# Six rounds of edge-conditioned message passing with GRU node updates

A Trainium2 kernel in raw Bass, and a series of changes to it. Each change is traced through the code, then its result is given.

The kernel normalises the node features, forms a first hidden state, and then runs six steps over 806 tiles of 128 edges, in 31 trips of two 13-tile batches each. In a trip, Pool gathers most source rows into `xg[u]` by DMA, while the tensor engine fetches the three tiles of `PE_TILES` by one-hot products with `h_parts`, and the vector engine masks and reduces them into `xg`. The vector engine spreads the rows over seven destination slots into `xm`, the tensor and scalar engines run the edge network and the per-slot sums, and a carry joins a node that crosses a tile border. Slot rows go to DRAM and are gathered per node into `agg` for a GRU update. Every crossing between engines, and every reuse of a buffer on one engine, is ordered by counting semaphores such as `xs_made`, `xm_ready`, `cand_made` and `batch_order`.

## The inputs

The reference program's inputs, by name, type and shape:

~~~text
x: float32 [3125, 32]
src: int32 [103125]
dst: int32 [103125]
edge_attr_32: float32 [103125, 32]
L0_gnn_lin0_w: float32 [32, 32]
L0_gnn_lin0_b: float32 [32]
L0_gnn_en1_w: float32 [128, 32]
L0_gnn_en1_b: float32 [128]
L0_gnn_en2_w: float32 [1024, 128]
L0_gnn_en2_b: float32 [1024]
L0_gnn_conv_bias: float32 [32]
L0_gnn_gru_wih: float32 [96, 32]
L0_gnn_gru_whh: float32 [96, 32]
L0_gnn_gru_bih: float32 [96]
L0_gnn_gru_bhh: float32 [96]
~~~

## The kernel

This version passes the check below.

~~~python
from contextlib import ExitStack
import numpy as np
import concourse.bass as bass
from concourse import mybir
F32 = mybir.dt.float32
BF16 = mybir.dt.bfloat16
I32 = mybir.dt.int32
ALU = mybir.AluOpType
ACT = mybir.ActivationFunctionType
AX = mybir.AxisListType
P = 128
N = 3125
E = 103125
D = 32
K = 128
STEPS = 6
LN_EPS = 1e-5
TILES = -(-E // P)
TB = 13
BATCHES = TILES // TB
ITERS = BATCHES // 2
HALF = 6
SLOTS = 7
TC = SLOTS * D
ROWS = TB * SLOTS
ROWS2 = 2 * ROWS
ZERO = BATCHES * ROWS
UNITS = -(-TB // 2)
G_BANKS = 3
EH_GROUPS = ((0, 4), (4, 7), (7, 10), (10, 13))
PE_TILES = ((0, 12), (1, 11), (1, 12))
NPE = len(PE_TILES)
DMA_TILES = [[t for t in range(TB) if (u, t) not in PE_TILES] for u in range(2)]
CH = -(-N // P)
NPAD = CH * P
GROUP = 4
GROUPS = -(-CH // GROUP)
LO_CH = 13
SLOT_FILL = ZERO // (TB * P // D) * (TB * P // D)
assert BATCHES * TB == TILES and ITERS * 2 == BATCHES and ITERS > CH
def chunks(g):
    return slice(g * GROUP, min(CH, g * GROUP + GROUP))
def group_size(g):
    return min(CH, g * GROUP + GROUP) - g * GROUP
def half_tiles(h):
    return slice(0, HALF) if h == 0 else slice(HALF, TB)
def dma_tiles(u, h):
    return [t for t in DMA_TILES[u] if (t >= HALF) == bool(h)]
def g_bank_wait(u, q):
    if q >= G_BANKS:
        return q - G_BANKS + 1
    if u == 0:
        return None
    return max(p for p in range(UNITS) if p % G_BANKS == q % G_BANKS) - UNITS + 1
def build(nc, x, src_t, src_pe_t, src_pe, dst_t, next_t, ends, attr_t, w1, w2, b2, w_gru, w_lin, conv_b, fold, out):
    with ExitStack() as ctx:
        def sb(name, shape, dt=F32):
            return ctx.enter_context(nc.sbuf_tensor(name, shape, dt))
        def bank(name):
            return ctx.enter_context(nc.psum_tensor(name, [P, 512], F32))
        def sem(name):
            return ctx.enter_context(nc.semaphore(name))
        table = nc.dram_tensor("node_table", (NPAD + 1, D), F32, kind="Internal").ap()
        slot_rows = nc.dram_tensor("slot_rows", (ZERO + 1, D), F32, kind="Internal").ap()
        lo_rows = nc.dram_tensor("lo_rows", (NPE * (ITERS + 1), P), BF16, kind="Internal").ap()
        w1_sb = sb("w1_sb", [P, K])
        w2_sb = sb("w2_sb", [K, D, D])
        b2_sb = sb("b2_sb", [P, D])
        fold_sb = sb("fold_sb", [P, D])
        w_gru_sb = sb("w_gru_sb", [2 * D + 2, 4 * D])
        w_lin_sb = sb("w_lin_sb", [2 * D + 2, D])
        conv_row = sb("conv_row", [1, D])
        conv_sb = sb("conv_sb", [P, D])
        ident = sb("ident", [P, P])
        ones_row = sb("ones_row", [1, P])
        zeros = sb("zeros", [1, D])
        eps = sb("eps", [P, 1])
        iota_i = sb("iota_i", [P, TILES], I32)
        iota_f = sb("iota_f", [P, TILES])
        part_i = sb("part_i", [P, 1], I32)
        part_f = sb("part_f", [P, 1])
        src_sb = sb("src_sb", [P, TILES + 2 * TB], I32)
        src_pe_t_sb = sb("src_pe_t_sb", [P, NPE * (ITERS + 1)], I32)
        src_pe_sb = sb("src_pe_sb", [NPE * (ITERS + 1), P], I32)
        chunk_f = sb("chunk_f", [P, NPE * (ITERS + 1)])
        lo_sb = sb("lo_sb", [NPE * (ITERS + 1), P], BF16)
        dst_i = sb("dst_i", [P, TILES], I32)
        nxt_i = sb("nxt_i", [P, TILES], I32)
        ends_i = sb("ends_i", [1, 2 * TILES], I32)
        ends_f = sb("ends_f", [1, 2 * TILES])
        dst_f = sb("dst_f", [P, TILES])
        junk = sb("junk", [P, TILES])
        first_b = sb("first_b", [P, TILES])
        last_b = sb("last_b", [P, TILES])
        carry_slot = sb("carry_slot", [P, TILES])
        mask = sb("mask", [P, TILES * SLOTS])
        node_i = sb("node_i", [P, CH], I32)
        node_f = sb("node_f", [P, CH])
        tile_a = sb("tile_a", [P, CH])
        tile_b = sb("tile_b", [P, CH])
        first_of_b = sb("first_of_b", [P, CH])
        iters_f = sb("iters_f", [P, CH])
        iters_needed = sb("iters_needed", [P, CH], I32)
        row_idx = sb("row_idx", [P, CH], I32)
        x_sb = sb("x_sb", [P, CH, D])
        mh = sb("mh", [P, CH, 2 * D])
        mh_t = sb("mh_t", [2 * D + 2, CH * P])
        h_parts = sb("h_parts", [P, 3, CH, D], BF16)
        agg = sb("agg", [P, CH, D])
        gates = sb("gates", [P, CH, 2 * D])
        cand = sb("cand", [P, CH, D])
        cand2 = sb("cand2", [P, CH, D])
        t0 = sb("t0", [P, CH])
        t1 = sb("t1", [P, CH])
        var = sb("var", [P, CH])
        std = sb("std", [P, CH])
        idx_now = [sb(f"idx_now{u}", [P, TB], I32) for u in range(2)]
        xg = [sb(f"xg{u}", [P, TB, D]) for u in range(2)]
        mask_now = [sb(f"mask_now{u}", [P, TB, SLOTS]) for u in range(2)]
        xm = [sb(f"xm{u}", [P, TB, D, SLOTS]) for u in range(2)]
        attr = [sb(f"attr{u}", [P, TB * P]) for u in range(2)]
        eh = [sb(f"eh{u}", [P, TB * K]) for u in range(2)]
        g_sb = sb("g_sb", [K, D, 2 * TB, SLOTS])
        xs_t = sb("xs_t", [P, ROWS2])
        sum_t = sb("sum_t", [P, 2 * TB, SLOTS])
        carry_mask = sb("carry_mask", [P, 2 * TB, SLOTS])
        carried = sb("carried", [P, 2 * TB, SLOTS])
        carry = sb("carry", [P, 2 * TB + 1])
        slot_sb = sb("slot_sb", [ROWS, 2, D])
        lo_now = sb("lo_now", [P, NPE * P], BF16)
        pick = sb("pick", [P, NPE * P], BF16)
        chunk_mask = sb("chunk_mask", [P, NPE, CH])
        kept = sb("kept", [P, D, CH])
        eh_ps = [bank(f"eh_ps{i}") for i in range(2)]
        g_ps = [bank(f"g_ps{i}") for i in range(G_BANKS)]
        cand_ps = [bank(f"cand_ps{i}") for i in range(2)]
        slot_bank = bank("slot_bank")
        sum_ps = slot_bank[:, 0:ROWS2]
        xs_ps = slot_bank[0:D, 192:192 + ROWS2]
        slot_ps = slot_bank[0:ROWS, 384:384 + 2 * D]
        t_ps = g_ps[0:2]
        node_ps = [g_ps[2], cand_ps[0]]
        x_zero = sem("x_zero")
        x_in = sem("x_in")
        src_in = sem("src_in")
        src_pe_in = sem("src_pe_in")
        edges_in = sem("edges_in")
        weights_in = sem("weights_in")
        zeroed = sem("zeroed")
        consts = sem("consts")
        consts_dve = sem("consts_dve")
        dve_order = sem("dve_order")
        prep_order = sem("prep_order")
        batch_order = sem("batch_order")
        ends_ready = sem("ends_ready")
        ends_made = sem("ends_made")
        var_ready = sem("var_ready")
        std_ready = sem("std_ready")
        lo_ready = sem("lo_ready")
        lo_out = sem("lo_out")
        lo_in = sem("lo_in")
        pick_ready = sem("pick_ready")
        cand_made = sem("cand_made")
        cand_read = sem("cand_read")
        rows_ready = sem("rows_ready")
        idx_staged = sem("idx_staged")
        gathered = [[sem(f"gathered{u}{h}") for h in range(2)] for u in range(2)]
        xm_ready = sem("xm_ready")
        attr_in = [sem(f"attr_in{u}") for u in range(2)]
        eh_made = sem("eh_made")
        eh_ready = sem("eh_ready")
        g_made = sem("g_made")
        g_ready = sem("g_ready")
        xs_made = sem("xs_made")
        xs_ready = sem("xs_ready")
        sum_made = sem("sum_made")
        sum_ready = sem("sum_ready")
        sum_carried = sem("sum_carried")
        slot_made = sem("slot_made")
        slot_copied = sem("slot_copied")
        slot_out = sem("slot_out")
        slot_zero = sem("slot_zero")
        agg_in = [sem(f"agg_in{g}") for g in range(GROUPS)]
        m_ready = sem("m_ready")
        mh_made = sem("mh_made")
        mht_ready = sem("mht_ready")
        node_made = sem("node_made")
        rz_ready = sem("rz_ready")
        pre_ready = sem("pre_ready")
        n_ready = sem("n_ready")
        h_ready = sem("h_ready")
        parts_ready = sem("parts_ready")
        table_out = sem("table_out")
        y_ready = sem("y_ready")
        out_done = sem("out_done")
        pool_passed = sem("pool_passed")
        pe_passed = sem("pe_passed")
        full = (N // P) * P
        block = ctx.enter_context(nc.Block())
        def node_io(dram, tile):
            return ((dram[0:full, :].rearrange("(c p) d -> p c d", p=P), tile[:, 0:CH - 1, :]),
                    (dram[full:N, :], tile[0:N - full, CH - 1, :]))
        @block.sync
        def _(sp):
            sp.wait_ge(x_zero, 1)
            for rows, place in node_io(x, x_sb):
                sp.dma_start(place, rows).then_inc(x_in, 16)
            sp.dma_start(w_lin_sb[:, :], w_lin).then_inc(weights_in, 16)
            sp.dma_start(src_sb[:, :], src_t).then_inc(src_in, 16)
            sp.dma_start(ends_i[:, :], ends).then_inc(edges_in, 16)
            sp.dma_start(dst_i[:, :], dst_t).then_inc(edges_in, 16)
            sp.dma_start(nxt_i[:, :], next_t).then_inc(edges_in, 16)
            sp.dma_start(src_pe_t_sb[:, :], src_pe_t).then_inc(src_pe_in, 16)
            sp.dma_start(src_pe_sb[:, :], src_pe).then_inc(src_pe_in, 16)
            for place, rows in ((w1_sb[:, :], w1), (w2_sb[:, :, :], w2), (b2_sb[:, :], b2), (w_gru_sb[:, :], w_gru),
                                (conv_row[:, :], conv_b), (fold_sb[:, :], fold)):
                sp.dma_start(place, rows).then_inc(weights_in, 16)
            sp.wait_ge(zeroed, 3)
            sp.dma_start(table[NPAD:NPAD + 1, :], zeros[:, :]).then_inc(table_out, 16)
            sp.wait_ge(slot_zero, 1)
            sp.dma_start(attr[0][0:D + 1, :], attr_t[:, 0:TB * P]).then_inc(attr_in[0], 16)
            node_rows = table[0:NPAD, :].rearrange("(c p) d -> p c d", p=P)
            for g in range(GROUPS):
                sp.wait_ge(h_ready, g + 1)
                sp.dma_start(node_rows[:, chunks(g), :], mh[:, chunks(g), D:2 * D]).then_inc(table_out, 16)
            sp.wait_ge(lo_ready, 1)
            sp.dma_start(lo_rows, lo_sb[:, :]).then_inc(lo_out, 16)
            sp.wait_ge(lo_out, 16)
            sp.dma_start(lo_now[:, :], lo_rows[0:NPE, :].rearrange("t e -> (t e)").partition_broadcast(P))\
              .then_inc(lo_in, 16)
            with sp.Fori(0, STEPS) as s:
                with sp.Fori(0, ITERS) as j:
                    for u in range(2):
                        n = s * BATCHES + j * 2 + u
                        sp.wait_ge(eh_made, n * 4 + 4)
                        sp.dma_start(attr[1 - u][0:D + 1, :], attr_t[:, bass.ds((j * 2 + u + 1) * (TB * P), TB * P)])\
                          .then_inc(attr_in[1 - u], 16)
                        if u == 0:
                            sp.wait_ge(pick_ready, s * ITERS + j + 1)
                            sp.dma_start(lo_now[:, :], lo_rows[bass.ds((j + 1) * NPE, NPE), :]
                                         .rearrange("t e -> (t e)").partition_broadcast(P)).then_inc(lo_in, 16)
                for g in range(GROUPS):
                    sp.wait_ge(h_ready, (s + 1) * GROUPS + (g + 1))
                    sp.dma_start(node_rows[:, chunks(g), :], mh[:, chunks(g), D:2 * D]).then_inc(table_out, 16)
            sp.wait_ge(y_ready, 1)
            for rows, place in node_io(out, agg):
                sp.dma_start(rows, place).then_inc(out_done, 16)
            sp.wait_ge(out_done, 32)
            sp.wait_ge(table_out, 16 * ((STEPS + 1) * GROUPS + 1))
            sp.wait_ge(attr_in[0], 16 * (STEPS * ITERS + 1))
            sp.wait_ge(attr_in[1], 16 * STEPS * ITERS)
            sp.wait_ge(lo_in, 16 * (STEPS * ITERS + 1))
        @block.gpsimd
        def _(pool):
            pool.memset(x_sb[:, :, :], 0.0).then_inc(x_zero, 1)
            pool.memset(ident[:, :], 0.0).then_inc(consts, 1)
            pool.wait_ge(consts, 1)
            pool.affine_select(out=ident[:, :], in_=ident[:, :], compare_op=ALU.not_equal, fill=1.0, base=0,
                               pattern=[[-1, P]], channel_multiplier=1).then_inc(consts, 1)
            pool.memset(zeros[:, :], 0.0).then_inc(zeroed, 1)
            for u in range(2):
                pool.memset(attr[u][:, :], 0.0).then_inc(zeroed, 1)
            pool.iota(node_i[:, :], pattern=[[P, CH]], base=0, channel_multiplier=1).then_inc(consts, 1)
            pool.iota(iota_i[:, :], pattern=[[1, TILES]], base=0, channel_multiplier=0).then_inc(consts, 1)
            pool.iota(part_i[:, :], pattern=[[0, 1]], base=0, channel_multiplier=1).then_inc(consts, 1)
            def step(s, needed=None):
                pool.wait_ge(table_out, s * (16 * GROUPS) + 16 * (GROUPS + 1))
                pool.sem_inc(pool_passed, 1)
                with pool.Fori(0, ITERS) as j:
                    for u in range(2):
                        n = s * BATCHES + j * 2 + u
                        pool.wait_ge(xs_made, n + 1)
                        pool.wait_ge(idx_staged, n + 1)
                        pool.sem_inc(pool_passed, 1)
                        for t in DMA_TILES[u]:
                            pool.indirect_dma_start(
                                xg[u][:, t, :], None, table,
                                bass.IndirectOffsetOnAxis(ap=idx_now[u][:, t:t + 1], axis=0))\
                                .then_inc(gathered[u][int(t >= HALF)], 16)
                if needed is None:
                    pool.wait_ge(rows_ready, 1)
                    needed = [pool.value_load(iters_needed[P - 1:P, chunks(g).stop - 1:chunks(g).stop],
                                              min_val=0, max_val=ITERS) for g in range(GROUPS)]
                for g in range(GROUPS):
                    pool.wait_ge(slot_out, (s * ITERS + needed[g]) * 16 + 48)
                    pool.sem_inc(pool_passed, 1)
                    for c in range(chunks(g).start, chunks(g).stop):
                        pool.indirect_dma_start(
                            agg[:, c, :], None, slot_rows,
                            bass.IndirectOffsetOnAxis(ap=row_idx[:, c:c + 1], axis=0)).then_inc(agg_in[g], 16)
                return needed
            needed = step(0)
            with pool.Fori(1, STEPS) as s:
                step(s, needed)
        @block.scalar
        def _(act):
            act.sem_inc(slot_copied, 1)
            act.wait_ge(zeroed, 3)
            act.dma_start(slot_rows[ZERO:ZERO + 1, :], zeros[:, :]).then_inc(slot_out, 16)
            act.dma_start(slot_rows[0:SLOT_FILL, :].rearrange("(p a) d -> p (a d)", a=TB * P // D),
                          attr[1][0:SLOT_FILL * D // (TB * P), :]).then_inc(slot_out, 16)
            act.dma_start(slot_rows[SLOT_FILL:ZERO, :].rearrange("r d -> (r d)").unsqueeze(0),
                          attr[1][0:1, 0:(ZERO - SLOT_FILL) * D]).then_inc(slot_out, 16)
            act.wait_ge(slot_out, 48)
            act.sem_inc(slot_zero, 1)
            act.wait_ge(var_ready, 1)
            nc.scalar.activation(std[:, :], var[:, :], ACT.Sqrt, bias=eps[:, :], scale=1.0 / D).then_inc(std_ready, 1)
            def transposed(g, done):
                act.wait_ge(mh_made, done + (g + 1))
                w = group_size(g) * P
                nc.scalar.copy(mh_t[0:2 * D, g * GROUP * P:g * GROUP * P + w], t_ps[g % 2][0:2 * D, 0:w])\
                    .then_inc(mht_ready, 1)
            for g in range(GROUPS):
                transposed(g, 0)
                act.wait_ge(node_made, g + 1)
                nc.scalar.activation(mh[:, chunks(g), D:2 * D],
                                     node_ps[g % 2][:, :].rearrange("p (c f) -> p c f", f=4 * D)[:, 0:group_size(g), 0:D],
                                     ACT.Relu).then_inc(h_ready, 1)
            def relu(n, v, groups):
                for g in groups:
                    a, b = EH_GROUPS[g]
                    act.wait_ge(eh_made, n * 4 + (4 + g + 1))
                    nc.scalar.activation(eh[v][:, a * K:b * K], eh_ps[g % 2][:, 0:(b - a) * K], ACT.Relu)\
                        .then_inc(eh_ready, 1)
            def g_out(n, u):
                for q in range(UNITS):
                    k = min(2, TB - 2 * q)
                    t = u * TB + 2 * q
                    act.wait_ge(g_made, n * UNITS + (q + 1))
                    nc.scalar.copy(g_sb[:, :, t:t + k, :],
                                   g_ps[q % G_BANKS][:, 0:k * TC].rearrange("k (t i r) -> k i t r", i=D, r=SLOTS))\
                        .then_inc(g_ready, 1)
            relu(0, 0, range(4))
            with act.Fori(0, STEPS) as s:
                with act.Fori(0, ITERS) as j:
                    n = s * BATCHES + j * 2
                    m = s * ITERS + j
                    relu(n + 1, 1, range(4))
                    g_out(n, 0)
                    relu(n + 2, 0, (0,))
                    g_out(n + 1, 1)
                    relu(n + 2, 0, (1,))
                    act.wait_ge(sum_made, m + 1)
                    nc.scalar.copy(sum_t[:, :, :].rearrange("p t r -> p (t r)"), sum_ps).then_inc(sum_ready, 1)
                    relu(n + 2, 0, (2, 3))
                    act.wait_ge(slot_made, m + 1)
                    act.wait_ge(slot_out, m * 16 + 48)
                    nc.scalar.copy(slot_sb[:, :, :].rearrange("p u d -> p (u d)"), slot_ps).then_inc(slot_copied, 1)
                    act.wait_ge(slot_copied, m + 2)
                    act.dma_start(slot_rows[bass.ds(j * ROWS2, ROWS2), :].rearrange("(u p) d -> p u d", u=2),
                                  slot_sb[:, :, :]).then_inc(slot_out, 16)
                for g in range(GROUPS):
                    transposed(g, (s + 1) * GROUPS)
                    act.wait_ge(node_made, (s + 1) * GROUPS + (g + 1))
                    gp = node_ps[g % 2][:, :].rearrange("p (c f) -> p c f", f=4 * D)
                    nc.scalar.activation(gates[:, chunks(g), :], gp[:, 0:group_size(g), 0:2 * D], ACT.Sigmoid)\
                        .then_inc(rz_ready, 1)
                    act.wait_ge(pre_ready, s * GROUPS + (g + 1))
                    nc.scalar.activation(cand2[:, chunks(g), :], cand[:, chunks(g), :], ACT.Tanh).then_inc(n_ready, 1)
            act.wait_ge(slot_out, 16 * (STEPS * ITERS + 3))
        @block.vector
        def _(dve):
            def chain(semaphore):
                count = [0]
                def link(ins, base=0):
                    count[0] += 1
                    ins.then_inc(semaphore, 1)
                    dve.wait_ge(semaphore, base + count[0])
                return link, count
            link, links = chain(dve_order)
            nc.vector.memset(ones_row[:, :], 1.0).then_inc(consts_dve, 1)
            nc.vector.memset(eps[:, :], LN_EPS).then_inc(consts_dve, 1)
            nc.vector.memset(mh_t[2 * D:2 * D + 2, :], 1.0).then_inc(consts_dve, 1)
            nc.vector.memset(mh[:, :, D:2 * D], 0.0).then_inc(consts_dve, 1)
            def over_d(a):
                return a[:, :].unsqueeze(2).broadcast_to([P, CH, D])
            dve.wait_ge(x_in, 32)
            link(nc.vector.reduce_sum(t0[:, :], x_sb[:, :, :], AX.X))
            link(nc.vector.tensor_scalar(t0[:, :], t0[:, :], 1.0 / D, None, ALU.mult))
            link(nc.vector.tensor_tensor(cand[:, :, :], x_sb[:, :, :], over_d(t0), ALU.subtract))
            link(nc.vector.tensor_tensor(cand2[:, :, :], cand[:, :, :], cand[:, :, :], ALU.mult))
            nc.vector.reduce_sum(var[:, :], cand2[:, :, :], AX.X).then_inc(var_ready, 1)
            dve.wait_ge(std_ready, 1)
            link(nc.vector.reciprocal(t1[:, :], std[:, :]))
            link(nc.vector.tensor_tensor(cand2[:, :, :], cand[:, :, :], over_d(t1), ALU.mult))
            nc.vector.tensor_scalar_max(mh[:, :, 0:D], cand2[:, :, :], 0.0).then_inc(m_ready, GROUPS)
            dve.wait_ge(src_in, 16)
            for u in range(2):
                nc.vector.tensor_copy(idx_now[u][:, :], src_sb[:, u * TB:(u + 1) * TB]).then_inc(idx_staged, 1)
            dve.wait_ge(edges_in, 48)
            nc.vector.tensor_copy(ends_f[:, :], ends_i[:, :]).then_inc(ends_ready, 1)
            dve.wait_ge(src_pe_in, 32)
            link(nc.vector.tensor_single_scalar(src_pe_sb[:, :], src_pe_sb[:, :], P - 1, ALU.bitwise_and))
            nc.vector.tensor_copy(lo_sb[:, :], src_pe_sb[:, :]).then_inc(lo_ready, 1)
            link(nc.vector.tensor_single_scalar(src_pe_t_sb[:, :], src_pe_t_sb[:, :], P.bit_length() - 1,
                                                ALU.logical_shift_right))
            link(nc.vector.tensor_copy(chunk_f[:, :], src_pe_t_sb[:, :]))
            dve.wait_ge(consts, 5)
            nc.vector.tensor_copy(iota_f[:, :], iota_i[:, :])
            nc.vector.tensor_copy(part_f[:, :], part_i[:, :])
            nc.vector.tensor_copy(node_f[:, :], node_i[:, :])
            nc.vector.tensor_copy(junk[:, :], nxt_i[:, :])
            nc.vector.memset(xs_t[:, :], 0.0)
            nc.vector.memset(carry[:, 0:1], 0.0)
            link(nc.vector.tensor_copy(dst_f[:, :], dst_i[:, :]))
            dve.wait_ge(ends_made, 1)
            half = TILES // 2
            for i, (row, a) in enumerate(((first_b, 0), (first_b, half), (last_b, 0), (last_b, half))):
                nc.vector.tensor_copy(row[:, a:a + half], (g_ps + cand_ps)[i][:, 0:half])
            link(nc.vector.tensor_copy(conv_sb[:, :], slot_bank[:, 0:D]))
            link(nc.vector.tensor_tensor(dst_f[:, :], dst_f[:, :], first_b[:, :], ALU.subtract))
            mask_tr = mask[:, :].rearrange("p (t r) -> p t r", r=SLOTS)
            for r in range(SLOTS):
                nc.vector.tensor_single_scalar(mask_tr[:, :, r], dst_f[:, :], float(r), ALU.is_equal)
            link(nc.vector.memset(carry_slot[:, TILES - 1:TILES], -1.0))
            link(nc.vector.tensor_tensor(junk[:, :], last_b[:, :], first_b[:, :], ALU.subtract))
            link(nc.vector.tensor_scalar(junk[:, :], junk[:, :], 1.0, None, ALU.add))
            link(nc.vector.tensor_tensor(carry_slot[:, 0:TILES - 1], first_b[:, 1:TILES], last_b[:, 0:TILES - 1],
                                         ALU.is_equal))
            link(nc.vector.tensor_tensor(carry_slot[:, 0:TILES - 1], carry_slot[:, 0:TILES - 1],
                                         junk[:, 0:TILES - 1], ALU.mult))
            link(nc.vector.tensor_scalar(carry_slot[:, 0:TILES - 1], carry_slot[:, 0:TILES - 1], -1.0, None, ALU.add))
            def split(g, base=0):
                h = mh[:, chunks(g), D:2 * D]
                a, b, c = (h_parts[:, i, chunks(g), :] for i in range(3))
                rest = cand[:, chunks(g), :]
                link(nc.vector.tensor_copy(a, h), base)
                link(nc.vector.tensor_tensor(rest, h, a, ALU.subtract), base)
                link(nc.vector.tensor_copy(b, rest), base)
                nc.vector.tensor_tensor(c, rest, b, ALU.subtract).then_inc(parts_ready, 1)
            for g in range(GROUPS):
                dve.wait_ge(h_ready, g + 1)
                split(g)
            def picks(w, m):
                dve.wait_ge(lo_in, m * 16 + 16)
                nc.vector.tensor_scalar(pick[:, :], lo_now[:, :], part_f[:, :], None, ALU.is_equal)\
                    .then_inc(pick_ready, 1)
                link_b(nc.vector.tensor_tensor(
                    chunk_mask[:, :, :], iota_f[:, 0:CH].unsqueeze(1).broadcast_to([P, NPE, CH]),
                    chunk_f[:, w].unsqueeze(2).broadcast_to([P, NPE, CH]), ALU.is_equal), b_base[0])
            link_b, links_b = chain(batch_order)
            b_base = [0]
            picks(slice(0, NPE), 0)
            first_links = links_b[0]
            per_iter = 10
            def iteration(s, j):
                m = s * ITERS + j
                links_b[0] = first_links
                base = m * per_iter
                b_base[0] = base
                def spread(u, h):
                    ts = half_tiles(h)
                    k = ts.stop - ts.start
                    nc.vector.tensor_tensor(
                        xm[u][:, ts, :, :], xg[u][:, ts, :].unsqueeze(3).broadcast_to([P, k, D, SLOTS]),
                        mask_now[u][:, ts, :].unsqueeze(2).broadcast_to([P, k, D, SLOTS]),
                        ALU.mult).then_inc(xm_ready, 1)
                def wait_gathered(u, h):
                    k = 16 * len(dma_tiles(u, h))
                    dve.wait_ge(gathered[u][h], m * k + k)
                def fetch(w):
                    u, t = PE_TILES[w]
                    dve.wait_ge(cand_made, m * NPE + (w + 1))
                    for i, cs in enumerate((slice(0, LO_CH), slice(LO_CH, CH))):
                        k = cs.stop - cs.start
                        ins = nc.vector.tensor_tensor(
                            kept[:, :, cs], cand_ps[i][:, 0:k * D].rearrange("p (c i) -> p i c", i=D),
                            chunk_mask[:, w, cs].unsqueeze(1).broadcast_to([P, D, k]), ALU.mult)
                        if i == 1:
                            ins.then_inc(cand_read, 1)
                            dve.wait_ge(cand_read, m * NPE + (w + 1))
                    link_b(nc.vector.reduce_sum(xg[u][:, t, :], kept[:, :, :], AX.X), base)
                def stage_masks(u):
                    link_b(nc.vector.tensor_copy(mask_now[u][:, :, :].rearrange("p t r -> p (t r)"),
                                                 mask[:, bass.ds((j * 2 + u) * ROWS, ROWS)]), base)
                def stage_idx(u):
                    nc.vector.tensor_copy(idx_now[u][:, :], src_sb[:, bass.ds((j * 2 + u + 2) * TB, TB)])\
                        .then_inc(idx_staged, 1)
                def xs_out(u, n):
                    dve.wait_ge(xs_made, n + 3)
                    nc.vector.tensor_copy(xs_t[0:D, u * ROWS:(u + 1) * ROWS], xs_ps[:, u * ROWS:(u + 1) * ROWS])\
                        .then_inc(xs_ready, 1)
                n = s * BATCHES + j * 2
                dve.wait_ge(xs_made, n + 1)
                stage_masks(0)
                wait_gathered(0, 0)
                spread(0, 0)
                fetch(0)
                wait_gathered(0, 1)
                spread(0, 1)
                stage_idx(0)
                fetch(1)
                dve.wait_ge(xs_made, n + 2)
                stage_masks(1)
                link_b(nc.vector.tensor_tensor(
                    carry_mask[:, :, :], iota_f[:, 0:SLOTS].unsqueeze(1).broadcast_to([P, 2 * TB, SLOTS]),
                    carry_slot[:, bass.ds(j * (2 * TB), 2 * TB)].unsqueeze(2).broadcast_to([P, 2 * TB, SLOTS]),
                    ALU.is_equal), base)
                xs_out(0, n)
                fetch(2)
                wait_gathered(1, 0)
                spread(1, 0)
                wait_gathered(1, 1)
                spread(1, 1)
                stage_idx(1)
                picks_next(m, j)
                xs_out(1, n + 1)
                dve.wait_ge(sum_ready, m + 1)
                link_b(nc.vector.tensor_tensor(carried[:, :, :], sum_t[:, :, :], carry_mask[:, :, :], ALU.mult), base)
                link_b(nc.vector.reduce_sum(carry[:, 1:2 * TB + 1], carried[:, :, :], AX.X), base)
                nc.vector.tensor_tensor(sum_t[:, :, 0], sum_t[:, :, 0], carry[:, 0:2 * TB], ALU.add)\
                    .then_inc(sum_carried, 1)
                dve.wait_ge(sum_carried, m + 1)
                link_b(nc.vector.tensor_copy(carry[:, 0:1], carry[:, 2 * TB:2 * TB + 1]), base)
                assert links_b[0] - first_links == per_iter, links_b[0] - first_links
            def picks_next(m, j):
                picks(bass.ds((j + 1) * NPE, NPE), m + 1)
            def update(s):
                base = s * per_step
                for g in range(GROUPS + 1):
                    if g < GROUPS:
                        k = group_size(g)
                        dve.wait_ge(agg_in[g], s * (16 * k) + 16 * k)
                        a = agg[:, chunks(g), :]
                        link(nc.vector.tensor_tensor(a, a, conv_sb[:, :].unsqueeze(1).broadcast_to([P, k, D]),
                                                     ALU.add), base)
                        nc.vector.tensor_scalar_max(mh[:, chunks(g), 0:D], a, 0.0).then_inc(m_ready, 1)
                    if g > 0:
                        q = g - 1
                        k = group_size(q)
                        c1, c2 = cand[:, chunks(q), :], cand2[:, chunks(q), :]
                        dve.wait_ge(rz_ready, s * GROUPS + (q + 1))
                        gp = node_ps[q % 2][:, :].rearrange("p (c f) -> p c f", f=4 * D)
                        link(nc.vector.tensor_tensor(c1, gates[:, chunks(q), 0:D], gp[:, 0:k, 3 * D:4 * D],
                                                     ALU.mult), base)
                        nc.vector.tensor_tensor(c1, c1, gp[:, 0:k, 2 * D:3 * D], ALU.add).then_inc(pre_ready, 1)
                        dve.wait_ge(n_ready, s * GROUPS + (q + 1))
                        link(nc.vector.tensor_tensor(c1, mh[:, chunks(q), D:2 * D], c2, ALU.subtract), base)
                        link(nc.vector.tensor_tensor(c1, c1, gates[:, chunks(q), D:2 * D], ALU.mult), base)
                        nc.vector.tensor_tensor(mh[:, chunks(q), D:2 * D], c1, c2, ALU.add).then_inc(h_ready, 1)
                        dve.wait_ge(h_ready, (s + 1) * GROUPS + (q + 1))
                        split(q, base)
            link_p, links_p = chain(prep_order)
            per_chunk = 4
            def find_rows(c):
                one = bass.ds(c, 1)
                node = node_f[:, one]
                links_p[0] = 0
                base = c * per_chunk
                link_p(nc.vector.tensor_scalar(junk[:, :], last_b[:, :], node, 0.0, ALU.is_lt, ALU.add,
                                               accum_out=tile_a[:, one]), base)
                link_p(nc.vector.tensor_scalar(junk[:, 0:ITERS], first_b[:, 0:TILES:2 * TB], node, 0.0, ALU.is_le,
                                               ALU.add, accum_out=iters_f[:, one]), base)
                link_p(nc.vector.tensor_scalar(junk[:, :], first_b[:, :], node, -1.0, ALU.is_le, ALU.add,
                                               accum_out=tile_b[:, one]), base)
                link_p(nc.vector.scalar_tensor_tensor(junk[:, :], iota_f[:, :], tile_b[:, one], first_b[:, :],
                                                      ALU.is_equal, ALU.mult, accum_out=first_of_b[:, one]), base)
            before = links[0]
            with dve.Fori(0, CH) as j:
                find_rows(j)
                iteration(0, j)
            with dve.Fori(CH, ITERS) as j:
                iteration(0, j)
            nc.vector.tensor_copy(iters_needed[:, :], iters_f[:, :])
            link(nc.vector.tensor_tensor(t0[:, :], tile_b[:, :], tile_a[:, :], ALU.subtract))
            link(nc.vector.tensor_tensor(t1[:, :], node_f[:, :], first_of_b[:, :], ALU.subtract))
            link(nc.vector.scalar_tensor_tensor(t1[:, :], tile_b[:, :], float(SLOTS), t1[:, :], ALU.mult, ALU.add))
            link(nc.vector.tensor_scalar(t1[:, :], t1[:, :], float(-ZERO), None, ALU.add))
            link(nc.vector.scalar_tensor_tensor(t1[:, :], t0[:, :], 0.0, t1[:, :], ALU.is_ge, ALU.mult))
            link(nc.vector.tensor_scalar(t1[:, :], t1[:, :], float(ZERO), 0.0, ALU.add, ALU.max))
            link(nc.vector.tensor_scalar(t1[:, :], t1[:, :], float(ZERO), None, ALU.min))
            nc.vector.tensor_copy(row_idx[:, :], t1[:, :]).then_inc(rows_ready, 1)
            before = links[0]
            per_step = 0
            update(0)
            per_step = links[0] - before
            with dve.Fori(1, STEPS) as s:
                with dve.Fori(0, ITERS) as j:
                    iteration(s, j)
                links[0] = before
                update(s)
            dve.wait_ge(h_ready, (STEPS + 1) * GROUPS)
            nc.vector.tensor_tensor(agg[:, :, :], x_sb[:, :, :], mh[:, :, D:2 * D], ALU.add).then_inc(y_ready, 1)
        @block.tensor
        def _(pe):
            pe.sem_inc(xs_made, 2)
            pe.sem_inc(eh_made, 4)
            def node_products(g, done, w_sb, m_done):
                pe.wait_ge(m_ready, m_done)
                pe.sem_inc(pe_passed, 1)
                for i in range(group_size(g)):
                    last = nc.tensor.transpose(t_ps[g % 2][0:2 * D, i * P:(i + 1) * P], mh[:, g * GROUP + i, :],
                                               ident[:, :])
                last.then_inc(mh_made, 1)
                pe.wait_ge(mht_ready, done + (g + 1))
                for i in range(group_size(g)):
                    c = g * GROUP + i
                    last = nc.tensor.matmul(node_ps[g % 2][:, i * 4 * D:i * 4 * D + w_sb.shape[1]],
                                            mh_t[:, c * P:(c + 1) * P], w_sb[:, :], start=True, stop=True)
                last.then_inc(node_made, 1)
            pe.wait_ge(consts, 2)
            pe.wait_ge(consts_dve, 4)
            pe.wait_ge(weights_in, 112)
            for g in range(GROUPS):
                if g >= 2:
                    pe.wait_ge(h_ready, g - 1)
                node_products(g, 0, w_lin_sb, GROUPS)
            pe.wait_ge(h_ready, GROUPS)
            pe.wait_ge(ends_ready, 1)
            half = TILES // 2
            for i in range(4):
                nc.tensor.matmul((g_ps + cand_ps)[i][:, 0:half], ones_row[:, :], ends_f[:, i * half:(i + 1) * half],
                                 start=True, stop=True)
            nc.tensor.matmul(slot_bank[:, 0:D], ones_row[:, :], conv_row[:, :], start=True, stop=True)\
                .then_inc(ends_made, 1)
            def edge_network(n, v, groups, first=False):
                for g in groups:
                    a, b = EH_GROUPS[g]
                    if not (first and g < 2):
                        pe.wait_ge(eh_ready, n * 4 + (g - 1))
                    for t in range(a, b):
                        last = nc.tensor.matmul(eh_ps[g % 2][:, (t - a) * K:(t - a + 1) * K],
                                                attr[v][:, t * P:(t + 1) * P], w1_sb[:, :], start=True, stop=True)
                    last.then_inc(eh_made, 1)
            def fetch(m, w):
                if w == 0:
                    pe.wait_ge(pick_ready, m + 1)
                else:
                    pe.wait_ge(cand_read, m * NPE + w)
                for i, cs in enumerate((slice(0, LO_CH), slice(LO_CH, CH))):
                    for part in range(3):
                        last = nc.tensor.matmul(cand_ps[i][:, 0:(cs.stop - cs.start) * D], pick[:, w * P:(w + 1) * P],
                                                h_parts[:, part, cs, :].rearrange("p c i -> p (c i)"),
                                                start=(part == 0), stop=(part == 2))
                last.then_inc(cand_made, 1)
            def edge_sums(n, u):
                pe.wait_ge(eh_ready, n * 4 + 4)
                for q in range(UNITS):
                    if q == 0:
                        pe.wait_ge(xm_ready, n * 2 + 1)
                    if 2 * q == HALF:
                        pe.wait_ge(xm_ready, n * 2 + 2)
                        if u == 1:
                            pe.wait_ge(xs_ready, n)
                        for t in range(TB):
                            a = u * ROWS + t * SLOTS
                            last = nc.tensor.matmul(xs_ps[:, a:a + SLOTS], xg[u][:, t, :], mask_now[u][:, t, :],
                                                    start=True, stop=True)
                        last.then_inc(xs_made, 1)
                    free = g_bank_wait(u, q)
                    if free is not None:
                        pe.wait_ge(g_ready, n * UNITS + free)
                    for t in range(2 * q, min(2 * q + 2, TB)):
                        last = nc.tensor.matmul(g_ps[q % G_BANKS][:, (t % 2) * TC:(t % 2 + 1) * TC],
                                                eh[u][:, t * K:(t + 1) * K],
                                                xm[u][:, t, :, :].rearrange("p i r -> p (i r)"),
                                                start=True, stop=True)
                    last.then_inc(g_made, 1)
            pe.wait_ge(attr_in[0], 16)
            edge_network(0, 0, range(4), first=True)
            with pe.Fori(0, STEPS) as s:
                pe.wait_ge(parts_ready, (s + 1) * GROUPS)
                pe.sem_inc(pe_passed, 1)
                with pe.Fori(0, ITERS) as j:
                    n = s * BATCHES + j * 2
                    m = s * ITERS + j
                    fetch(m, 0)
                    pe.wait_ge(attr_in[1], m * 16 + 16)
                    edge_network(n + 1, 1, (0, 1))
                    fetch(m, 1)
                    edge_network(n + 1, 1, (2, 3))
                    pe.wait_ge(slot_copied, m + 1)
                    edge_sums(n, 0)
                    fetch(m, 2)
                    pe.wait_ge(attr_in[0], m * 16 + 32)
                    edge_network(n + 2, 0, (0,))
                    edge_sums(n + 1, 1)
                    edge_network(n + 2, 0, (1,))
                    pe.wait_ge(g_ready, n * UNITS + 2 * UNITS)
                    pe.wait_ge(xs_ready, n + 2)
                    for i in range(D):
                        q = i % 4
                        nc.tensor.matmul(sum_ps[q * D:(q + 1) * D, :], w2_sb[:, i, :],
                                         g_sb[:, i, :, :].rearrange("k t r -> k (t r)"),
                                         start=(i < 4), stop=(i >= D - 4 and q > 0), tile_position=(0, q * D))
                    nc.tensor.matmul(sum_ps[0:D, :], b2_sb[:, :], xs_t[:, :], start=False, stop=True,
                                     tile_position=(0, 0)).then_inc(sum_made, 1)
                    edge_network(n + 2, 0, (2, 3))
                    pe.wait_ge(sum_carried, m + 1)
                    for u in range(2):
                        last = nc.tensor.matmul(slot_ps[:, u * D:(u + 1) * D],
                                                sum_t[:, u * TB:(u + 1) * TB, :].rearrange("p t r -> p (t r)"),
                                                fold_sb[:, :], start=True, stop=True)
                    last.then_inc(slot_made, 1)
                for g in range(GROUPS):
                    if g >= 2:
                        pe.wait_ge(pre_ready, s * GROUPS + (g - 1))
                    node_products(g, (s + 1) * GROUPS, w_gru_sb, (s + 1) * GROUPS + (g + 1))
def kernel(x, src, dst, edge_attr_32, L0_gnn_lin0_w, L0_gnn_lin0_b, L0_gnn_en1_w, L0_gnn_en1_b, L0_gnn_en2_w,
           L0_gnn_en2_b, L0_gnn_conv_bias, L0_gnn_gru_wih, L0_gnn_gru_whh, L0_gnn_gru_bih, L0_gnn_gru_bhh):
    import concourse.bacc as bacc
    from concourse.bass_utils import run_bass_kernel_spmd
    pad = TILES * P - E
    x, src, dst, attr, w_lin, b_lin, w1, b1, w2, b2, conv_b, wih, whh, bih, bhh = (
        np.asarray(a) for a in (x, src, dst, edge_attr_32, L0_gnn_lin0_w, L0_gnn_lin0_b, L0_gnn_en1_w, L0_gnn_en1_b,
                                L0_gnn_en2_w, L0_gnn_en2_b, L0_gnn_conv_bias, L0_gnn_gru_wih, L0_gnn_gru_whh,
                                L0_gnn_gru_bih, L0_gnn_gru_bhh))
    def zeros(*shape):
        return np.zeros(shape, np.float32)
    src_p = np.concatenate([src, np.full(pad, NPAD, np.int32)]).reshape(TILES, P)
    dst_p = np.concatenate([dst, np.repeat(dst[-1:], pad)])
    next_p = np.concatenate([dst_p[1:], dst_p[-1:]])
    ends = np.concatenate([dst_p[0::P], dst_p[P - 1::P]])[None, :]
    src_p = np.concatenate([src_p, src_p[0:2 * TB]], 0)
    src_pe = np.stack([src_p[u * TB + t::2 * TB] for u, t in PE_TILES], 1).reshape(NPE * (ITERS + 1), P)
    attr_t = np.concatenate([attr.T, zeros(D, pad)], 1)
    attr_t = np.concatenate([attr_t, np.ones((1, TILES * P), np.float32)], 0)
    attr_t = np.concatenate([attr_t, attr_t[:, 0:TB * P]], 1)
    w_gru = np.concatenate([
        np.concatenate([wih.T, zeros(D, D)], 1),
        np.concatenate([whh.T[:, 0:2 * D], zeros(D, D), whh.T[:, 2 * D:3 * D]], 1),
        np.concatenate([bih, zeros(D)])[None, :],
        np.concatenate([bhh[0:2 * D], zeros(D), bhh[2 * D:3 * D]])[None, :]], 0)
    arrays = {
        "x_in": x,
        "src_t": src_p.T,
        "src_pe_t": src_pe.T,
        "src_pe": src_pe,
        "dst_t": dst_p.reshape(TILES, P).T,
        "next_t": next_p.reshape(TILES, P).T,
        "ends": ends,
        "attr_t": attr_t,
        "w1_t": np.concatenate([w1.T, b1[None, :], zeros(P - D - 1, K)], 0),
        "w2_t": w2.reshape(D, D, K).transpose(2, 0, 1),
        "b2_t": np.concatenate([b2.reshape(D, D), zeros(P - D, D)], 0),
        "w_gru_t": w_gru,
        "w_lin_t": np.concatenate([w_lin.T, zeros(D, D), b_lin[None, :], zeros(1, D)], 0),
        "conv_b": conv_b[None, :],
        "fold": np.tile(np.eye(D, dtype=np.float32), (P // D, 1)),
    }
    arrays = {k: np.ascontiguousarray(v) for k, v in arrays.items()}
    nc = bacc.Bacc("TRN2", target_bir_lowering=False, num_devices=1)
    args = [nc.dram_tensor(k, v.shape, mybir.dt.from_np(v.dtype), kind="ExternalInput").ap()
            for k, v in arrays.items()]
    out = nc.dram_tensor("out", (N, D), F32, kind="ExternalOutput").ap()
    build(nc, *args, out)
    r = run_bass_kernel_spmd(nc, [arrays], core_ids=[0])
    return r.results[0]["out"]
~~~

## The check

Each version is built for the chip and then run in the instruction-level simulator with its race detector on. The run must end, and the outputs must be finite and agree with the reference within bounds. A version can fail by a data race (a PSUM bank conflict among them), a semaphore race, a deadlock, NaN or inf, wrong values, a read of memory that it has not written, or a refusal by the build. The simulator fills memory that was never written with NaN and refuses most reads of bytes that still belong to an earlier tile.

## Change 1, to the kernel above

~~~diff
--- before.py
+++ after.py
@@ -510,7 +510,6 @@
                 link_b(nc.vector.reduce_sum(carry[:, 1:2 * TB + 1], carried[:, :, :], AX.X), base)
                 nc.vector.tensor_tensor(sum_t[:, :, 0], sum_t[:, :, 0], carry[:, 0:2 * TB], ALU.add)\
                     .then_inc(sum_carried, 1)
-                dve.wait_ge(sum_carried, m + 1)
                 link_b(nc.vector.tensor_copy(carry[:, 0:1], carry[:, 2 * TB:2 * TB + 1]), base)
                 assert links_b[0] - first_links == per_iter, links_b[0] - first_links
             def picks_next(m, j):
~~~

The change removes the wait on `sum_carried` between the vector add into `sum_t[:, :, 0]` and the copy into `carry[:, 0:1]`. Two things are to be checked: whether the add has finished reading `carry[:, 0:2 * TB]` before the copy's write to column 0 can land, and whether column `2 * TB`, which the copy reads, is complete through the link on the `reduce_sum` that writes it.

The add takes `carry[:, 0:2 * TB]`, columns 0 to 25, and increments only `sum_carried`. The copy behind it writes `carry[:, 0:1]`, which lies inside that range. The last count that the vector engine has waited for at this point is the `batch_order` link of the `reduce_sum`, which stands before the add. The copy's own link waits only after the copy is issued. So no wait between the two covers the add, and its read of column 0 is open when the copy's write is issued.

For the source, `reduce_sum` writes `carry[:, 1:2 * TB + 1]`, columns 1 to 26, through `link_b`, which increments `batch_order` and waits for it. Column 26 is therefore complete before the copy reads it.

What remains is a write after a read of `carry` column 0 with queue order alone between them. On a chip the strict FIFO queue sends the add's first element, column 0, into the pipeline before the copy starts; the rule that is broken is the race detector's, which counts the order of these two vector instructions only through a wait or an explicit drain.

Verdict: it fails with a data race.

Result: the version failed with a data race.

~~~text
RaceCondition: Single-core race (core 0)
WRITE(carry) without proper synchronization with prior op READ(carry) which is DVE instruction #104, but this WRITE is only synchronized with DVE instructions through #103.
Prior Instruction I-1286 : DVE TensorTensor wait:S[batch_order]>=R[DVE_tmp_1283] out=[dt.float32@sum_t_set:[[182, 128], [7, 26]]] in=[dt.float32@sum_t_set:[[182, 128], [7, 26]], dt.float32@carry_set:[[27, 128], [1, 26]]] op=AluOpType.add  update:S[sum_carried]++1
Current Instruction I-1287 : DVE TensorCopy out=[dt.float32@carry_set:[[27, 128], [1, 1]]] in=[dt.float32@carry_set+26:[[27, 128], [1, 1]]]  update:S[batch_order]++1
~~~

## Change 2, to the kernel above

~~~diff
--- before.py
+++ after.py
@@ -28,7 +28,7 @@
 UNITS = -(-TB // 2)
 G_BANKS = 3
 EH_GROUPS = ((0, 4), (4, 7), (7, 10), (10, 13))
-PE_TILES = ((0, 12), (1, 11), (1, 12))
+PE_TILES = ((1, 10), (1, 11), (1, 12))
 NPE = len(PE_TILES)
 DMA_TILES = [[t for t in range(TB) if (u, t) not in PE_TILES] for u in range(2)]
 CH = -(-N // P)
~~~

The change replaces tile `(0, 12)` with `(1, 10)` in `PE_TILES`, so batch 0 is gathered wholly by DMA and all three fetched tiles belong to batch 1. Two things are to be checked: whether `DMA_TILES`, the `gathered` counts and `src_pe` all follow the new list, and whether the previous odd batch's `xs_ps` matmuls have finished reading `xg[1]` before `fetch(0)` and `fetch(1)` overwrite its tiles.

`DMA_TILES` is computed from `PE_TILES`, so batch 0 now lists 13 tiles and batch 1 lists 0 to 9. Pool adds 16 per listed tile to `gathered[u][int(t >= HALF)]`, which gives 96 and 112 for batch 0 and 96 and 64 for batch 1. `wait_gathered` takes `16 * len(dma_tiles(u, h))` from the same list. On the host, `src_p[u * TB + t::2 * TB]` now starts at rows 23, 24 and 25 of 832 and yields 32 rows each, which is `ITERS + 1`. All three follow the list.

`fetch(0)` and `fetch(1)` write tiles 10 and 11 of `xg[1]` before the trip's wait for `xs_made` at n + 2. The trip before ran `xs_out(1, n + 1)`, whose wait is, in the present n, `xs_made` at n + 2. With the initial 2, that covers the matmuls of batch n - 1. Those matmuls had waited for `xm_ready` of both halves, so the `spread` reads are over too. In the first trip the tiles have had no reader. `fetch(2)` precedes `spread(1, 1)`, so all three tiles are ready for it.

Verdict: it passes the check.

Result: the version passed the check.

## Change 3, to the kernel above

This one passes the check and is taken as given; some later changes start from it.

~~~diff
--- before.py
+++ after.py
@@ -74,6 +74,7 @@
         ident = sb("ident", [P, P])
         ones_row = sb("ones_row", [1, P])
         zeros = sb("zeros", [1, D])
+        act_warm = sb("act_warm", [P, 1])
         eps = sb("eps", [P, 1])
         iota_i = sb("iota_i", [P, TILES], I32)
         iota_f = sb("iota_f", [P, TILES])
@@ -116,6 +117,7 @@
         std = sb("std", [P, CH])
         idx_now = [sb(f"idx_now{u}", [P, TB], I32) for u in range(2)]
         xg = [sb(f"xg{u}", [P, TB, D]) for u in range(2)]
+        xs_in = [sb(f"xs_in{u}", [P, TB, D]) for u in range(2)]
         mask_now = [sb(f"mask_now{u}", [P, TB, SLOTS]) for u in range(2)]
         xm = [sb(f"xm{u}", [P, TB, D, SLOTS]) for u in range(2)]
         attr = [sb(f"attr{u}", [P, TB * P]) for u in range(2)]
~~~

## Change 4, on top of change 3

~~~diff
--- before.py
+++ after.py
@@ -28,7 +28,7 @@
 UNITS = -(-TB // 2)
 G_BANKS = 3
 EH_GROUPS = ((0, 4), (4, 7), (7, 10), (10, 13))
-PE_TILES = ((0, 12), (1, 11), (1, 12))
+PE_TILES = ((1, 10), (1, 11), (1, 12))
 NPE = len(PE_TILES)
 DMA_TILES = [[t for t in range(TB) if (u, t) not in PE_TILES] for u in range(2)]
 CH = -(-N // P)
@@ -143,6 +143,7 @@
         t_ps = g_ps[0:2]
         node_ps = [g_ps[2], cand_ps[0]]
         x_zero = sem("x_zero")
+        warmed = sem("warmed")
         x_in = sem("x_in")
         src_in = sem("src_in")
         src_pe_in = sem("src_pe_in")
@@ -167,6 +168,7 @@
         rows_ready = sem("rows_ready")
         idx_staged = sem("idx_staged")
         gathered = [[sem(f"gathered{u}{h}") for h in range(2)] for u in range(2)]
+        xg_read = sem("xg_read")
         xm_ready = sem("xm_ready")
         attr_in = [sem(f"attr_in{u}") for u in range(2)]
         eh_made = sem("eh_made")
@@ -271,7 +273,7 @@
                 with pool.Fori(0, ITERS) as j:
                     for u in range(2):
                         n = s * BATCHES + j * 2 + u
-                        pool.wait_ge(xs_made, n + 1)
+                        pool.wait_ge(xg_read, n + 1)
                         pool.wait_ge(idx_staged, n + 1)
                         pool.sem_inc(pool_passed, 1)
                         for t in DMA_TILES[u]:
@@ -332,11 +334,13 @@
                     nc.scalar.copy(g_sb[:, :, t:t + k, :],
                                    g_ps[q % G_BANKS][:, 0:k * TC].rearrange("k (t i r) -> k i t r", i=D, r=SLOTS))\
                         .then_inc(g_ready, 1)
+            nc.scalar.preload_act_table(ACT.Sigmoid)
             relu(0, 0, range(4))
             with act.Fori(0, STEPS) as s:
                 with act.Fori(0, ITERS) as j:
                     n = s * BATCHES + j * 2
                     m = s * ITERS + j
+                    nc.scalar.activation(act_warm[:, :], eps[:, :], ACT.Relu).then_inc(warmed, 1)
                     relu(n + 1, 1, range(4))
                     g_out(n, 0)
                     relu(n + 2, 0, (0,))
@@ -457,6 +461,8 @@
                         xm[u][:, ts, :, :], xg[u][:, ts, :].unsqueeze(3).broadcast_to([P, k, D, SLOTS]),
                         mask_now[u][:, ts, :].unsqueeze(2).broadcast_to([P, k, D, SLOTS]),
                         ALU.mult).then_inc(xm_ready, 1)
+                    if h == 1:
+                        nc.vector.tensor_copy(xs_in[u][:, :, :], xg[u][:, :, :]).then_inc(xg_read, 1)
                 def wait_gathered(u, h):
                     k = 16 * len(dma_tiles(u, h))
                     dve.wait_ge(gathered[u][h], m * k + k)
@@ -487,21 +493,21 @@
                 stage_masks(0)
                 wait_gathered(0, 0)
                 spread(0, 0)
-                fetch(0)
                 wait_gathered(0, 1)
                 spread(0, 1)
                 stage_idx(0)
-                fetch(1)
+                fetch(0)
                 dve.wait_ge(xs_made, n + 2)
                 stage_masks(1)
                 link_b(nc.vector.tensor_tensor(
                     carry_mask[:, :, :], iota_f[:, 0:SLOTS].unsqueeze(1).broadcast_to([P, 2 * TB, SLOTS]),
                     carry_slot[:, bass.ds(j * (2 * TB), 2 * TB)].unsqueeze(2).broadcast_to([P, 2 * TB, SLOTS]),
                     ALU.is_equal), base)
-                xs_out(0, n)
-                fetch(2)
+                fetch(1)
                 wait_gathered(1, 0)
                 spread(1, 0)
+                fetch(2)
+                xs_out(0, n)
                 wait_gathered(1, 1)
                 spread(1, 1)
                 stage_idx(1)
@@ -586,6 +592,7 @@
         @block.tensor
         def _(pe):
             pe.sem_inc(xs_made, 2)
+            pe.sem_inc(xg_read, 2)
             pe.sem_inc(eh_made, 4)
             def node_products(g, done, w_sb, m_done):
                 pe.wait_ge(m_ready, m_done)
@@ -635,18 +642,21 @@
                                                 h_parts[:, part, cs, :].rearrange("p c i -> p (c i)"),
                                                 start=(part == 0), stop=(part == 2))
                 last.then_inc(cand_made, 1)
-            def edge_sums(n, u):
+            def edge_sums(n, u, between={}):
                 pe.wait_ge(eh_ready, n * 4 + 4)
                 for q in range(UNITS):
                     if q == 0:
                         pe.wait_ge(xm_ready, n * 2 + 1)
+                    if q in between:
+                        fetch(*between[q])
                     if 2 * q == HALF:
                         pe.wait_ge(xm_ready, n * 2 + 2)
+                        pe.wait_ge(xg_read, n + 3)
                         if u == 1:
                             pe.wait_ge(xs_ready, n)
                         for t in range(TB):
                             a = u * ROWS + t * SLOTS
-                            last = nc.tensor.matmul(xs_ps[:, a:a + SLOTS], xg[u][:, t, :], mask_now[u][:, t, :],
+                            last = nc.tensor.matmul(xs_ps[:, a:a + SLOTS], xs_in[u][:, t, :], mask_now[u][:, t, :],
                                                     start=True, stop=True)
                         last.then_inc(xs_made, 1)
                     free = g_bank_wait(u, q)
@@ -666,14 +676,12 @@
                 with pe.Fori(0, ITERS) as j:
                     n = s * BATCHES + j * 2
                     m = s * ITERS + j
-                    fetch(m, 0)
                     pe.wait_ge(attr_in[1], m * 16 + 16)
                     edge_network(n + 1, 1, (0, 1))
-                    fetch(m, 1)
+                    fetch(m, 0)
                     edge_network(n + 1, 1, (2, 3))
                     pe.wait_ge(slot_copied, m + 1)
-                    edge_sums(n, 0)
-                    fetch(m, 2)
+                    edge_sums(n, 0, between={HALF // 2: (m, 1), UNITS - 1: (m, 2)})
                     pe.wait_ge(attr_in[0], m * 16 + 32)
                     edge_network(n + 2, 0, (0,))
                     edge_sums(n + 1, 1)
~~~

The change fetches three batch-1 tiles later, copies `xg` into `xs_in` for the `xs_ps` matmuls, gates gathers on `xg_read`, and adds a table preload and warm-up activation. Two things are to be checked: whether `xg_read` at `n + 1` means every read of the old `xg[u]` is over, and whether the new `fetch` orders on the tensor and vector engines let each wait be met.

`xg_read` starts at 2 and gains 1 per batch from the copy into `xs_in[u]`, so n + 1 on Pool means that the copy of batch n - 2, the last user of that `xg[u]`, has completed. Both `spread` multiplies stand before the copy in the vector engine's strict FIFO, and the `xs_ps` matmuls now read `xs_in[u]`. So the old reads are over. The copy itself stands behind the vector engine's wait for `xs_made` at n + 1 (batch 0 of the trip) or n + 2 (batch 1), so the matmuls that read the old `xs_in[u]` are over as well. For tiles 10 to 12 of `xg[1]`, the preceding trip's `xs_out(1, n + 1)` needed matmuls that had themselves waited for that copy.

On the tensor engine fetch 0 needs `pick_ready`, given before the trip. Fetch 1, at q = 3, needs `cand_read` 3m + 1 from vector `fetch(0)`, which needs fetch 0. Next, `xm_ready` 2n + 2 and `xg_read` n + 3 come from `spread(0, 1)`, ahead of vector `fetch(0)`. Fetch 2, at q = 6, needs `cand_read` 3m + 2 from vector `fetch(1)`. `xs_out(0, n)` needs `xs_made` n + 3, made at q = 3. `edge_sums(n + 1, 1)` needs `spread(1, 1)`, which follows these. Each wait points to earlier work. On the scalar engine the warm-up reads `eps`, which the `Sqrt` activation has read before it, and writes `act_warm`, which nothing reads.

Verdict: it passes the check.

Result: the version passed the check.

## Change 5, on top of change 3

~~~diff
--- before.py
+++ after.py
@@ -143,6 +143,7 @@
         t_ps = g_ps[0:2]
         node_ps = [g_ps[2], cand_ps[0]]
         x_zero = sem("x_zero")
+        warmed = sem("warmed")
         x_in = sem("x_in")
         src_in = sem("src_in")
         src_pe_in = sem("src_pe_in")
@@ -167,6 +168,7 @@
         rows_ready = sem("rows_ready")
         idx_staged = sem("idx_staged")
         gathered = [[sem(f"gathered{u}{h}") for h in range(2)] for u in range(2)]
+        xg_read = sem("xg_read")
         xm_ready = sem("xm_ready")
         attr_in = [sem(f"attr_in{u}") for u in range(2)]
         eh_made = sem("eh_made")
@@ -487,21 +489,21 @@
                 stage_masks(0)
                 wait_gathered(0, 0)
                 spread(0, 0)
-                fetch(0)
                 wait_gathered(0, 1)
                 spread(0, 1)
                 stage_idx(0)
-                fetch(1)
+                fetch(0)
                 dve.wait_ge(xs_made, n + 2)
                 stage_masks(1)
                 link_b(nc.vector.tensor_tensor(
                     carry_mask[:, :, :], iota_f[:, 0:SLOTS].unsqueeze(1).broadcast_to([P, 2 * TB, SLOTS]),
                     carry_slot[:, bass.ds(j * (2 * TB), 2 * TB)].unsqueeze(2).broadcast_to([P, 2 * TB, SLOTS]),
                     ALU.is_equal), base)
-                xs_out(0, n)
-                fetch(2)
+                fetch(1)
                 wait_gathered(1, 0)
                 spread(1, 0)
+                fetch(2)
+                xs_out(0, n)
                 wait_gathered(1, 1)
                 spread(1, 1)
                 stage_idx(1)
@@ -586,6 +588,7 @@
         @block.tensor
         def _(pe):
             pe.sem_inc(xs_made, 2)
+            pe.sem_inc(xg_read, 2)
             pe.sem_inc(eh_made, 4)
             def node_products(g, done, w_sb, m_done):
                 pe.wait_ge(m_ready, m_done)
@@ -635,13 +638,16 @@
                                                 h_parts[:, part, cs, :].rearrange("p c i -> p (c i)"),
                                                 start=(part == 0), stop=(part == 2))
                 last.then_inc(cand_made, 1)
-            def edge_sums(n, u):
+            def edge_sums(n, u, between={}):
                 pe.wait_ge(eh_ready, n * 4 + 4)
                 for q in range(UNITS):
                     if q == 0:
                         pe.wait_ge(xm_ready, n * 2 + 1)
+                    if q in between:
+                        fetch(*between[q])
                     if 2 * q == HALF:
                         pe.wait_ge(xm_ready, n * 2 + 2)
+                        pe.wait_ge(xg_read, n + 3)
                         if u == 1:
                             pe.wait_ge(xs_ready, n)
                         for t in range(TB):
~~~

The change moves the vector engine's `fetch` calls and `xs_out(0, n)` later, adds semaphores `warmed` and `xg_read`, and makes `edge_sums` wait on `xg_read`. Two things are to be checked: whether the increments of `xg_read` bring it to `n + 3` for every batch, and whether each tile in `PE_TILES`, `(0, 12)` included, is written into `xg` before the `spread` that reads it.

`pe.sem_inc(xg_read, 2)` is the one increment of `xg_read`, and `edge_sums` asks for n + 3, which is 3 for batch 0. The count stays at 2, so this wait can never be met. The tensor engine reaches it only after `pe.wait_ge(xm_ready, n * 2 + 2)`, and that count comes from `spread(0, 1)` on the vector engine. The fault is real, but it lies behind `spread(0, 1)`.

`PE_TILES` still begins with `(0, 12)`, so `DMA_TILES[0]` holds tiles 0 to 11, and `wait_gathered(0, 1)` is met by six gathers, tiles 6 to 11. Tile 12 of `xg[0]` is written by the `reduce_sum` of `fetch(0)`, which now stands after `spread(0, 1)` and `stage_idx(0)`.

In the first trip `xs_made` is already 2, so the gathers run and the vector engine comes to `spread(0, 1)`. Its `half_tiles(1)` is 6 to 12, so it reads `xg[0][:, 6:13, :]` with tile 12 never written. On a chip the product would take leftover bytes there, and the tensor engine would then stop at the `xg_read` wait.

Verdict: it reads memory that it has not written, or goes out of bounds.

Result: the version read memory that it had not written, or went out of bounds.

~~~text
RuntimeError: Attempt to read data for sbuf tensor xg0 (id: 60) accessed memory that's partially uninitialized
~~~

## Change 6, on top of change 4

~~~diff
--- before.py
+++ after.py
@@ -273,7 +273,7 @@
                 with pool.Fori(0, ITERS) as j:
                     for u in range(2):
                         n = s * BATCHES + j * 2 + u
-                        pool.wait_ge(xg_read, n + 1)
+                        pool.wait_ge(xs_made, n + 1)
                         pool.wait_ge(idx_staged, n + 1)
                         pool.sem_inc(pool_passed, 1)
                         for t in DMA_TILES[u]:
@@ -334,13 +334,11 @@
                     nc.scalar.copy(g_sb[:, :, t:t + k, :],
                                    g_ps[q % G_BANKS][:, 0:k * TC].rearrange("k (t i r) -> k i t r", i=D, r=SLOTS))\
                         .then_inc(g_ready, 1)
-            nc.scalar.preload_act_table(ACT.Sigmoid)
             relu(0, 0, range(4))
             with act.Fori(0, STEPS) as s:
                 with act.Fori(0, ITERS) as j:
                     n = s * BATCHES + j * 2
                     m = s * ITERS + j
-                    nc.scalar.activation(act_warm[:, :], eps[:, :], ACT.Relu).then_inc(warmed, 1)
                     relu(n + 1, 1, range(4))
                     g_out(n, 0)
                     relu(n + 2, 0, (0,))
~~~

The change gates the gathers on `xs_made` instead of `xg_read` and removes the Sigmoid table preload and the per-iteration activation into `act_warm`. Two things are to be checked: whether `xs_made` at `n + 1` implies that `spread` and the copy into `xs_in` have finished reading the old `xg[u]`, and whether nothing remaining depends on the preload, on `warmed` or on `act_warm`.

`xs_made` starts at 2 and gains 1 per batch from the last of the 13 `xs_ps` matmuls. So n + 1 on Pool means that batch n - 2, which last used the same `xg[u]`, has made its sums. For that batch `edge_sums` had first passed `pe.wait_ge(xm_ready, n * 2 + 2)`, which covers both `spread` halves, and `pe.wait_ge(xg_read, n + 3)`, which with the initial 2 covers its own copy into `xs_in[u]`. Both readers of `xg[u]` have thus finished before a gather overwrites it. The sums of batch n - 2 belong to the preceding trip, so Pool waits on nothing that its own gathers must feed.

Apart from the two declarations, the removed activation was the only line that named `warmed` or `act_warm`. The waits left in the scalar engine's loops name `eh_made`, `g_made`, `sum_made`, `slot_made`, `slot_out`, `slot_copied`, `mh_made`, `node_made` and `pre_ready`. As for the table, the Trainium skill, page "ScalarE: Activation LUTs", states that the compiler back end places a load before every activation that needs one. The `Relu`, `Sigmoid` and `Tanh` activations keep their tables.

Verdict: it passes the check.

Result: the version passed the check.
